# A change to a kernel

A Trainium2 kernel in Tile for eight cores. Each change is traced through the code before it is run; then its result is given, and at the end why.

## The kernel

This version passes the check below.

~~~python
import numpy as np
import ml_dtypes
import concourse.bass as bass
from concourse import mybir
from concourse.libnrt import PhysicalAddress, get_dma_mask_from_physical, logical_to_physical_core_id
F32 = mybir.dt.float32
BF = mybir.dt.bfloat16
U32 = mybir.dt.uint32
ALU = mybir.AluOpType
ACTF = mybir.ActivationFunctionType
AX = mybir.AxisListType
P = 128
NT = 8
D = 256
H = 16
HD = 16
FF = 1024
NR = 8
ALL = ("core_a", "core_b", "hbm")
def input_shard_spec():
    return {
        "L0_attn_x": (ALL, None, None),
        "L0_ffn_fc1_A": (None, "core_a", None),
        "L0_ffn_fc1_B": (None, None, ("core_b", "hbm")),
        "L0_ffn_fc2_A": (None, ALL, None),
    }
C_COS, C_SIN, C_ID, C_CAUSAL, C_BLK = 0, 128, 256, 384, 512
C_END = 512 + 136
K_IOTA, K_LT, K_RQ, K_I, K_ONE, K_NH = 0, 128, 192, 193, 194, 322
K_END = 323
def _tables():
    scale = float(HD ** (-0.25))
    half = HD // 2
    inv = (1.0 / np.float32(10000.0) ** (np.arange(half, dtype=np.float32) / np.float32(half))).astype(np.float32)
    fr = np.arange(NT * P, dtype=np.float32)[:, None] * inv[None, :]
    cos = np.cos(fr).astype(np.float32) * scale
    sin = np.sin(fr).astype(np.float32) * scale
    bt = np.zeros((P, C_END), np.float32)
    for t in range(NT):
        c, s = cos[t * P:(t + 1) * P], sin[t * P:(t + 1) * P]
        bt[:, C_COS + t * 16:C_COS + t * 16 + 16] = np.concatenate([c, c], 1)
        bt[:, C_SIN + t * 16:C_SIN + t * 16 + 16] = np.concatenate([-s, s], 1)
    bt[:, C_ID:C_ID + P] = np.eye(P)
    j, i = np.meshgrid(np.arange(P), np.arange(P), indexing="ij")
    bt[:, C_CAUSAL:C_CAUSAL + P] = (i >= j)
    for h in range(8):
        bt[h * 16:(h + 1) * 16, C_BLK + h * 17:C_BLK + (h + 1) * 17] = 1.0
    ft = np.zeros((P, K_END), np.float32)
    ft[:, K_IOTA:K_IOTA + P] = (np.arange(P) % 32)[None, :]
    ii = np.arange(P)
    ft[:, K_LT:K_LT + 64] = (np.arange(64)[None, :] < ii[:, None])
    ft[:, K_RQ] = ii // 32
    ft[:, K_I] = ii
    ft[:, K_ONE:K_ONE + P] = 1.0
    ft[:, K_NH] = -0.5
    return bt.astype(ml_dtypes.bfloat16), ft
def send(cc, arm, sem, every, cols, src):
    lg = arm.logical
    r = lg % NR
    phys = [logical_to_physical_core_id(lg - r + k, arm.node_id_4, trn_type="TRN2") for k in range(NR)]
    masks = [get_dma_mask_from_physical(p, phys[0]) for p in phys]
    dst = PhysicalAddress.from_phys(phys[0])
    cc.remote_dma(every[:, r, cols], src, remote_sem=sem, pid=dst.pnc, routing_id=dst.rid, dma_engine_mask=masks[r])
    if r == 0:
        cc.wait_inc(sem, sum(m.bit_count() for m in masks), acquire=[every[:, :, cols]])
def kernel(tc, ins, outs):
    nc = tc.nc
    x_d, wqkv_d, wout_d = ins["L0_attn_x"], ins["L0_attn_w_qkv"], ins["L0_attn_w_out"]
    a1_d, b1_d = ins["L0_ffn_fc1_A"], ins["L0_ffn_fc1_B"]
    a2_d, b2_d = ins["L0_ffn_fc2_A"], ins["L0_ffn_fc2_B"]
    lg = [ins["L0_ffn_fc1_logits"], ins["L0_ffn_fc2_logits"]]
    out = outs[0]
    bt_np, ft_np = _tables()
    bt_d = nc.inline_tensor(bt_np, name="ktab_bf")
    ft_d = nc.inline_tensor(ft_np, name="ktab_f32")
    with (
        tc.sbuf_pool(name="pers", bufs=1) as pp,
        tc.sbuf_pool(name="work", bufs=2) as wp,
        tc.psum_pool(name="ps", bufs=1) as ps,
    ):
        def S(shape, dt=F32, name="s_ps"):
            return ps.tile(shape, dt, name=name, tag="S", bufs=4)
        def T(shape, dt=BF, name="t_ps"):
            return ps.tile(shape, dt, name=name, tag="T", bufs=2)
        def M(shape, dt=F32, name="m_ps"):
            return ps.tile(shape, dt, name=name, tag="M", bufs=2)
        lrow = pp.tile([64, 2, 64], BF, name="lrow")
        lcolb = pp.tile([64, 2], BF, name="lcolb")
        ft = pp.tile([P, K_END], F32, name="ft")
        bt = pp.tile([P, C_END], BF, name="bt")
        x_sb = pp.tile([P, NT, D], BF, name="x_sb")
        wqkv = pp.tile([P, 2, 768], BF, name="wqkv")
        wout = pp.tile([P, 2, D], BF, name="wout")
        xv = x_d[0].rearrange("(t p) d -> p t d", p=P)
        for s in range(2):
            nc.gpsimd.dma_start(out=lrow[:, s, :], in_=lg[s].rearrange("(o k) -> o k", o=1).to_broadcast([64, 64]))
            nc.gpsimd.dma_start(out=lcolb[:, s:s + 1], in_=lg[s].rearrange("(k o) -> k o", o=1))
        nc.scalar.dma_start(out=bt[:], in_=bt_d[:, :])
        nc.sync.dma_start(out=x_sb[:, 0:4], in_=xv[:, 0:4])
        nc.scalar.dma_start(out=wqkv[:], in_=wqkv_d.rearrange("(a p) n -> p a n", p=P))
        nc.scalar.dma_start(out=ft[:], in_=ft_d[:, :])
        nc.sync.dma_start(out=x_sb[:, 4:8], in_=xv[:, 4:8])
        nc.sync.dma_start(out=wout[:], in_=wout_d.rearrange("(a p) n -> p a n", p=P))
        ident = bt[:, C_ID:C_ID + P]
        causal = bt[:, C_CAUSAL:C_CAUSAL + P]
        lcol = pp.tile([64, 2], F32, name="lcol")
        nc.vector.tensor_copy(out=lcol[:], in_=lcolb[:])
        nmax = pp.tile([64, 2], F32, name="nmax")
        nc.vector.tensor_reduce(out=nmax[:], in_=lrow[:], axis=AX.X, op=ALU.max, negate=True)
        gt = pp.tile([64, 2], F32, name="gt")
        eq = pp.tile([64, 2], F32, name="eq")
        rank = pp.tile([64, 2], F32, name="rank")
        ee = pp.tile([64, 2, 2], F32, name="ee")
        esel = pp.tile([64, 2], F32, name="esel")
        junk = pp.tile([64, 64], F32, name="junk")
        perm = pp.tile([64, 2, P], F32, name="perm")
        widx = []
        for s in range(2):
            nc.vector.tensor_scalar(out=junk[:], in0=lrow[:, s, :], scalar1=lcol[:, s:s + 1], scalar2=None,
                                    op0=ALU.is_gt, op1=ALU.add, accum_out=gt[:, s:s + 1])
            nc.vector.scalar_tensor_tensor(out=junk[:], in0=lrow[:, s, :], scalar=lcol[:, s:s + 1],
                                           in1=ft[0:64, K_LT:K_LT + 64], op0=ALU.is_equal, op1=ALU.mult,
                                           accum_out=eq[:, s:s + 1])
            nc.scalar.activation(out=ee[:, s, 1:2], in_=lcol[:, s:s + 1], func=ACTF.Exp, bias=nmax[:, s:s + 1])
            nc.vector.tensor_copy(out=ee[:, s, 0:1], in_=ft[0:64, K_I:K_I + 1])
        nc.vector.tensor_tensor(out=rank[:], in0=gt[:], in1=eq[:], op=ALU.add)
        for s in range(2):
            nc.vector.tensor_scalar(out=perm[:, s, :], in0=ft[0:64, K_IOTA:K_IOTA + P], scalar1=rank[:, s:s + 1],
                                    scalar2=None, op0=ALU.is_equal)
            nc.vector.scalar_tensor_tensor(out=esel[:, s:s + 1], in0=rank[:, s:s + 1], scalar=31.5,
                                           in1=ee[:, s, 1:2], op0=ALU.is_lt, op1=ALU.mult)
        for s in range(2):
            pi = M([P, 2], name="pi")
            nc.tensor.matmul(pi[:], lhsT=perm[:, s, :], rhs=ee[:, s, :], start=True, stop=True)
            psu = M([P, 1], name="psu")
            nc.tensor.matmul(psu[:], lhsT=ft[0:64, K_ONE:K_ONE + P], rhs=esel[:, s:s + 1], start=True, stop=True)
            idxa = pp.tile([32, 1], U32, name=f"idxa{s}")
            idxb = pp.tile([P, 1], U32, name=f"idxb{s}")
            rs = pp.tile([P, 1], F32, name=f"rs{s}")
            w = pp.tile([P, 1], F32, name=f"w{s}")
            nc.vector.tensor_copy(out=idxa[:], in_=pi[0:32, 0:1])
            nc.vector.tensor_scalar(out=idxb[:], in0=pi[:, 0:1], scalar1=4.0, scalar2=ft[:, K_RQ:K_RQ + 1],
                                    op0=ALU.mult, op1=ALU.add)
            nc.vector.reciprocal(out=rs[:], in_=psu[:])
            nc.vector.tensor_tensor(out=w[:], in0=pi[:, 1:2], in1=rs[:], op=ALU.mult)
            widx.append((idxa, idxb, w))
        abig, bbig = [], []
        RUN = 8192 - 48
        for s, (ad, bd) in enumerate(((a1_d, b1_d), (a2_d, b2_d))):
            idxa, idxb, w = widx[s]
            ab = pp.tile([P, 8192], BF, name=f"ab{s}")
            bb = pp.tile([P, 16, 256], BF, name=f"bb{s}")
            nc.gpsimd.indirect_dma_start(
                out=bb[:].rearrange("p a b -> p (a b)"), out_offset=None,
                in_=bd.rearrange("k (q r) f -> (k q) (r f)", q=4),
                in_offset=bass.IndirectOffsetOnAxis(ap=idxb[:, 0:1], axis=0))
            for rq in range(4):
                nc.gpsimd.indirect_dma_start(
                    out=ab[32 * rq:32 * rq + 32, 0:RUN], out_offset=None,
                    in_=ad.rearrange("k d r -> k (d r)"),
                    in_offset=bass.IndirectOffsetOnAxis(ap=idxa[:, 0:1], axis=0),
                    element_offset=rq * 16)
            abig.append(ab)
            bbig.append(bb)
        xT = pp.tile([P, 2, NT, P], BF, name="xT")
        qT = pp.tile([P, 2, 2, NT, P], BF, name="qT")
        kT = pp.tile([P, 2, NT, P], BF, name="kT")
        ktok = pp.tile([P, NT, D], BF, name="ktok")
        vaug = pp.tile([P, NT, H, 17], BF, name="vaug")
        nc.gpsimd.memset(vaug[:], 1.0)
        qx = [pp.tile([P, 2, D], BF, name=f"qx{i}") for i in range(2)]
        for q in qx:
            nc.gpsimd.memset(q[:], 0.0)
        def a1(t):
            xt_ps = T([P, 2, P], name="xt_ps")
            for a in range(2):
                nc.tensor.transpose(xt_ps[:, a, :], x_sb[:, t, a * P:(a + 1) * P], ident)
            nc.vector.tensor_copy(out=xT[:, :, t, :], in_=xt_ps[:])
            qk_ps = S([P, 512], name="qk_ps")
            v_ps = S([P, 256], name="v_ps")
            for a in range(2):
                nc.tensor.matmul(qk_ps[:], lhsT=xT[:, a, t, :], rhs=wqkv[:, a, 0:512], start=(a == 0), stop=(a == 1))
            for a in range(2):
                nc.tensor.matmul(v_ps[:], lhsT=xT[:, a, t, :], rhs=wqkv[:, a, 512:768], start=(a == 0), stop=(a == 1))
            qk = wp.tile([P, 512], BF, name="qk")
            nc.scalar.copy(out=qk[:], in_=qk_ps[:])
            nc.scalar.copy(out=vaug[:, t, :, 0:16], in_=v_ps[:].rearrange("p (h e) -> p h e", h=H))
            ta = wp.tile([P, 512], BF, name="ta")
            tb = wp.tile([P, 512], BF, name="tb")
            cosv = bt[:, C_COS + t * 16:C_COS + t * 16 + 16].unsqueeze(1).to_broadcast([P, 32, 16])
            nc.vector.tensor_tensor(out=ta[:].rearrange("p (h e) -> p h e", e=16),
                                    in0=qk[:].rearrange("p (h e) -> p h e", e=16), in1=cosv, op=ALU.mult)
            qk4 = qk[:].rearrange("p (h u e) -> p h u e", u=2, e=8)
            tb4 = tb[:].rearrange("p (h u e) -> p h u e", u=2, e=8)
            for u in range(2):
                sv = bt[:, C_SIN + t * 16 + u * 8:C_SIN + t * 16 + u * 8 + 8].unsqueeze(1).to_broadcast([P, 32, 8])
                nc.vector.tensor_tensor(out=tb4[:, :, u, :], in0=qk4[:, :, 1 - u, :], in1=sv, op=ALU.mult)
            tt = wp.tile([P, 512], BF, name="tt")
            nc.vector.tensor_tensor(out=tt[:], in0=ta[:], in1=tb[:], op=ALU.add)
            te = wp.tile([P, 512], BF, name="te")
            nc.scalar.activation(out=te[:], in_=tt[:], func=ACTF.Exp)
            t1 = wp.tile([P, 512], BF, name="t1")
            nc.vector.tensor_scalar(out=t1[:], in0=tt[:], scalar1=1.0, scalar2=None, op0=ALU.add)
            tu = wp.tile([P, 512], BF, name="tu")
            nc.vector.tensor_scalar(out=tu[:], in0=te[:], scalar1=1.0, scalar2=None, op0=ALU.min)
            q = qx[t % 2]
            for o in range(2):
                def ev(ap):
                    return ap.rearrange("p (g o e) -> p g o e", o=2, e=16)[:, :, o, :]
                nc.vector.tensor_tensor(out=ev(q[:, o, :]), in0=ev(t1[:, 0:256]), in1=ev(tu[:, 0:256]), op=ALU.max)
            nc.vector.tensor_tensor(out=ktok[:, t, :], in0=t1[:, 256:512], in1=tu[:, 256:512], op=ALU.max)
            tr = T([P, 6, P], name="tr_ps")
            for a in range(2):
                for o in range(2):
                    nc.tensor.transpose(tr[:, a * 2 + o, :], q[:, o, a * P:(a + 1) * P], ident)
                nc.tensor.transpose(tr[:, 4 + a, :], ktok[:, t, a * P:(a + 1) * P], ident)
            nc.vector.tensor_copy(out=qT[:, :, :, t, :].rearrange("p a o k -> p (a o) k"), in_=tr[:, 0:4, :])
            nc.scalar.copy(out=kT[:, :, t, :], in_=tr[:, 4:6, :])
        for t in range(NT):
            a1(t)
        x1 = pp.tile([P, NT, D], BF, name="x1")
        st_ps = M([P, 2, 136], name="st_ps")
        eps_nh = ft[:, K_NH:K_NH + 1]
        def rstd_of(src_ps, tagn):
            st6 = wp.tile([P, 6], F32, name="st6" + tagn)
            mv = wp.tile([P, 2], F32, name="mv" + tagn)
            ve = wp.tile([P, 1], F32, name="ve" + tagn)
            rstd = wp.tile([P, 1], F32, name="rstd" + tagn)
            nc.vector.bn_stats(out=st6[:], in_=src_ps)
            nc.vector.bn_aggr(out=mv[:], in_=st6[:])
            nc.gpsimd.tensor_scalar(out=ve[:], in0=mv[:, 1:2], scalar1=1e-5, scalar2=None, op0=ALU.add)
            nc.gpsimd.tensor_tensor(out=rstd[:], in0=ve[:], in1=eps_nh, op=ALU.pow)
            return mv, rstd
        def a2(t):
            if t > 0:
                st = wp.tile([P, 2, 136], BF, name="st")
                nc.vector.tensor_tensor(out=st[:], in0=st_ps[:],
                                        in1=bt[:, C_BLK:C_BLK + 136].unsqueeze(1).to_broadcast([P, 2, 136]), op=ALU.mult)
            sc = [S([P, 2, 2, P], name="sc") for _ in range(4)]
            for a in range(2):
                for g in range(4):
                    r = slice(32 * g, 32 * g + 32)
                    nc.tensor.matmul(sc[g][:, a, :, :], lhsT=kT[r, a, t, :], rhs=qT[r, a, :, t, :],
                                     start=(a == 0), stop=(a == 1), skip_group_check=True)
            sT = wp.tile([P, 4, 2, 2, P], BF, name="sT")
            for g in range(4):
                if g < 2:
                    nc.vector.tensor_tensor(
                        out=sT[:, g].rearrange("p a o k -> p (a o) k"), in0=sc[g][:].rearrange("p a o k -> p (a o) k"),
                        in1=causal.unsqueeze(1).to_broadcast([P, 4, P]), op=ALU.mult)
                else:
                    sr = wp.tile([P, 4, P], BF, name="sr")
                    nc.scalar.copy(out=sr[:], in_=sc[g][:].rearrange("p a o k -> p (a o) k"))
                    nc.gpsimd.affine_select(out=sT[:, g].rearrange("p a o k -> p (a o) k"), in_=sr[:],
                                            pattern=[[0, 4], [1, P]], compare_op=ALU.is_ge, fill=0.0, base=0,
                                            channel_multiplier=-1)
            o_ps = M([P, H, 17], name="o_ps")
            first = True
            if t > 0:
                for a in range(2):
                    for o in range(2):
                        nc.tensor.matmul(o_ps[:, a * 8:(a + 1) * 8, :], lhsT=qT[:, a, o, t, :], rhs=st[:, a, :],
                                         start=first, stop=False, skip_group_check=True)
                        first = False
            for g in range(4):
                for a in range(2):
                    for o in range(2):
                        h = a * 8 + 2 * g + o
                        last = (g == 3 and a == 1 and o == 1)
                        nc.tensor.matmul(o_ps[:, h, :], lhsT=sT[:, g, a, o, :], rhs=vaug[:, t, h, :],
                                         start=first, stop=last, skip_group_check=True)
                        first = False
            if t < NT - 1:
                for a in range(2):
                    nc.tensor.matmul(st_ps[:, a, :], lhsT=ktok[:, t, a * P:(a + 1) * P],
                                     rhs=vaug[:, t, a * 8:(a + 1) * 8, :],
                                     start=(t == 0 and a == 0), stop=True, skip_group_check=True)
            den = wp.tile([P, H], F32, name="den")
            rec = wp.tile([P, H], F32, name="rec")
            nc.vector.tensor_scalar(out=den[:], in0=o_ps[:, :, 16], scalar1=1e-6, scalar2=None, op0=ALU.max)
            nc.vector.reciprocal(out=rec[:], in_=den[:])
            ob = wp.tile([P, D], BF, name="ob")
            nc.vector.tensor_tensor(out=ob[:].rearrange("p (h e) -> p h e", e=16), in0=o_ps[:, :, 0:16],
                                    in1=rec[:].unsqueeze(2).to_broadcast([P, H, 16]), op=ALU.mult)
            ot_ps = T([P, 2, P], name="ot_ps")
            for a in range(2):
                nc.tensor.transpose(ot_ps[:, a, :], ob[:, a * P:(a + 1) * P], ident)
            oT = wp.tile([P, 2, P], BF, name="oT")
            nc.scalar.copy(out=oT[:], in_=ot_ps[:])
            y_ps = T([P, D], F32, name="y_ps")
            for a in range(2):
                nc.tensor.matmul(y_ps[:], lhsT=oT[:, a, :], rhs=wout[:, a, :], start=(a == 0), stop=False,
                                 skip_group_check=True)
            for a in range(2):
                nc.tensor.matmul(y_ps[:, a * P:(a + 1) * P], lhsT=xT[:, a, t, :], rhs=ident, start=False,
                                 stop=(a == 1), skip_group_check=True)
            mv, rstd = rstd_of(y_ps[:], "a")
            nc.vector.tensor_scalar(out=x1[:, t, :], in0=y_ps[:], scalar1=mv[:, 0:1], scalar2=rstd[:],
                                    op0=ALU.subtract, op1=ALU.mult)
        for t in range(NT):
            a2(t)
        wmine = pp.tile([P, 512], BF, name="wmine")
        wall = pp.tile([P, NR, 512], BF, name="wall")
        for s in range(2):
            w = widx[s][2]
            bbs = pp.tile([P, 16, 256], BF, name=f"bbs{s}")
            nc.vector.tensor_scalar(out=bbs[:], in0=bbig[s][:], scalar1=w[:], scalar2=None, op0=ALU.mult)
            w_ps = M([P, 256], name="w_ps")
            av = abig[s][:].rearrange("p (d r) -> p d r", r=64)
            for r in range(16):
                nc.tensor.matmul(w_ps[:], lhsT=av[:, :, r], rhs=bbs[:, r, :], start=(r == 0), stop=(r == 15))
            nc.scalar.copy(out=wmine[:, s * 256:(s + 1) * 256], in_=w_ps[:])
        with tc.collective(replica_groups=[list(range(NR))], shared_outs=[wall[:]], sems=1) as cc:
            (recv,) = cc.sems
            inc = cc.remote_dma_broadcast_einops(wall[:], wmine[:], remote_sem=recv, repeat="R p f -> S p R f")
            cc.wait_inc(recv, inc, acquire=[wall[:]])
        mine = pp.tile([P, NT, D], BF, name="mine")
        def ffn(t):
            x1t_ps = T([P, 2, P], name="x1t_ps")
            for a in range(2):
                nc.tensor.transpose(x1t_ps[:, a, :], x1[:, t, a * P:(a + 1) * P], ident)
            x1T = wp.tile([P, 2, P], BF, name="x1T")
            nc.vector.tensor_copy(out=x1T[:], in_=x1t_ps[:])
            hT = wp.tile([P, 8, P], BF, name="hT")
            for hf in range(2):
                h_ps = S([P, 4, P], name="h_ps")
                for j in range(4):
                    ft_i = hf * 4 + j
                    for a in range(2):
                        c0 = (ft_i % 2) * P
                        nc.tensor.matmul(h_ps[:, j, :], lhsT=wall[:, a * 4 + ft_i // 2, c0:c0 + P], rhs=x1T[:, a, :],
                                         start=(j == 0 and a == 0), stop=(a == 1), skip_group_check=True)
                nc.scalar.activation(out=hT[:, hf * 4:(hf + 1) * 4, :], in_=h_ps[:], func=ACTF.Gelu_apprx_tanh)
            y_ps = M([P, D], name="y2_ps")
            for f in range(8):
                nc.tensor.matmul(y_ps[:], lhsT=hT[:, f, :], rhs=wall[:, f, 256:512], start=(f == 0), stop=False,
                                 skip_group_check=True)
            for a in range(2):
                nc.tensor.matmul(y_ps[:, a * P:(a + 1) * P], lhsT=x1T[:, a, :], rhs=ident, start=False, stop=(a == 1),
                                 skip_group_check=True)
            mv, rstd = rstd_of(y_ps[:], "f")
            nc.vector.tensor_scalar(out=mine[:, t, :], in0=y_ps[:], scalar1=mv[:, 0:1], scalar2=rstd[:],
                                    op0=ALU.subtract, op1=ALU.mult)
        every = pp.tile([P, NR, NT * D], BF, name="every")
        nc.gpsimd.memset(every[:], 0.0)
        NP = 4
        TP = NT // NP
        with tc.collective(replica_groups=[list(range(NR))], shared_outs=[every[:]], sems=NP) as cc:
            for pc in range(NP):
                for t in range(pc * TP, (pc + 1) * TP):
                    ffn(t)
                cols = slice(pc * TP * D, (pc + 1) * TP * D)
                for arm in tc.SwitchCoreId([mybir.EngineType.Pool], n=256):
                    send(cc, arm, cc.sems[pc], every, cols, mine[:, pc * TP:(pc + 1) * TP, :].rearrange("p t d -> p (t d)"))
                for tt in range(TP):
                    t = pc * TP + tt
                    eng = nc.sync if tt % 2 == 0 else nc.scalar
                    eng.dma_start(out=out[:, t * P:(t + 1) * P, :].rearrange("r p d -> p r d"),
                                  in_=every[:, :, t * D:(t + 1) * D])
~~~

## The check

Each version is built for the chip and then run in the instruction-level simulator with its race detector on. The run must end, and the outputs must be finite and agree with the reference within bounds. A version can fail by a data race, a semaphore race, a deadlock, NaN or inf, wrong values, a read of memory that it has not written, or a refusal by the build. The simulator fills memory that was never written with NaN and refuses most reads of bytes that still belong to an earlier tile. Tile gives a tile its slot at its first write; tiles of one tag take their slots in the order in which the code first writes them, while other ready work may be reordered; a deadlock over slots is found when the kernel is built.

## Change 1, to the kernel above

~~~diff
--- before.py
+++ after.py
@@ -1,3 +1,4 @@
+import contextlib
 import numpy as np
 import ml_dtypes
 import concourse.bass as bass
@@ -73,17 +74,21 @@
     bt_np, ft_np = _tables()
     bt_d = nc.inline_tensor(bt_np, name="ktab_bf")
     ft_d = nc.inline_tensor(ft_np, name="ktab_f32")
+    ENG = mybir.EngineType
+    CH = [list(range(NR))]
     with (
         tc.sbuf_pool(name="pers", bufs=1) as pp,
-        tc.sbuf_pool(name="work", bufs=2) as wp,
+        tc.sbuf_pool(name="work", bufs=3) as wp,
         tc.psum_pool(name="ps", bufs=1) as ps,
+        contextlib.ExitStack() as es,
     ):
+        es.enter_context(tc.manual_schedule(engines={ENG.PE, ENG.Activation, ENG.DVE, ENG.Pool}))
         def S(shape, dt=F32, name="s_ps"):
             return ps.tile(shape, dt, name=name, tag="S", bufs=4)
-        def T(shape, dt=BF, name="t_ps"):
-            return ps.tile(shape, dt, name=name, tag="T", bufs=2)
-        def M(shape, dt=F32, name="m_ps"):
-            return ps.tile(shape, dt, name=name, tag="M", bufs=2)
+        def Y(shape, dt=F32, name="y_ps"):
+            return ps.tile(shape, dt, name=name, tag="Y", bufs=2)
+        def O(shape, dt=F32, name="o_ps"):
+            return ps.tile(shape, dt, name=name, tag="O", bufs=1)
         lrow = pp.tile([64, 2, 64], BF, name="lrow")
         lcolb = pp.tile([64, 2], BF, name="lcolb")
         ft = pp.tile([P, K_END], F32, name="ft")
@@ -92,99 +97,121 @@
         wqkv = pp.tile([P, 2, 768], BF, name="wqkv")
         wout = pp.tile([P, 2, D], BF, name="wout")
         xv = x_d[0].rearrange("(t p) d -> p t d", p=P)
+        nc.scalar.dma_start(out=bt[:], in_=bt_d[:, :])
+        nc.sync.dma_start(out=x_sb[:, 0:2], in_=xv[:, 0:2])
+        nc.scalar.dma_start(out=wqkv[:], in_=wqkv_d.rearrange("(a p) n -> p a n", p=P))
         for s in range(2):
-            nc.gpsimd.dma_start(out=lrow[:, s, :], in_=lg[s].rearrange("(o k) -> o k", o=1).to_broadcast([64, 64]))
-            nc.gpsimd.dma_start(out=lcolb[:, s:s + 1], in_=lg[s].rearrange("(k o) -> k o", o=1))
-        nc.scalar.dma_start(out=bt[:], in_=bt_d[:, :])
-        nc.sync.dma_start(out=x_sb[:, 0:4], in_=xv[:, 0:4])
-        nc.scalar.dma_start(out=wqkv[:], in_=wqkv_d.rearrange("(a p) n -> p a n", p=P))
+            nc.sync.dma_start(out=lrow[:, s, :], in_=lg[s].rearrange("(o k) -> o k", o=1).to_broadcast([64, 64]))
+            nc.sync.dma_start(out=lcolb[:, s:s + 1], in_=lg[s].rearrange("(k o) -> k o", o=1))
         nc.scalar.dma_start(out=ft[:], in_=ft_d[:, :])
-        nc.sync.dma_start(out=x_sb[:, 4:8], in_=xv[:, 4:8])
+        nc.sync.dma_start(out=x_sb[:, 2:8], in_=xv[:, 2:8])
         nc.sync.dma_start(out=wout[:], in_=wout_d.rearrange("(a p) n -> p a n", p=P))
         ident = bt[:, C_ID:C_ID + P]
         causal = bt[:, C_CAUSAL:C_CAUSAL + P]
+        every = pp.tile([P, NR, NT * D], BF, name="every")
+        vaug = pp.tile([P, NT, H, 17], BF, name="vaug")
+        qx = [pp.tile([P, 2, D], BF, name=f"qx{i}") for i in range(3)]
+        nc.gpsimd.memset(vaug[:, :, :, 16:17], 1.0)
+        for q in qx:
+            nc.gpsimd.memset(q[:], 0.0)
+        nc.vector.memset(every[:, 0:3], 0.0)
+        nc.gpsimd.memset(every[:, 3:6], 0.0)
+        for r in (6, 7):
+            nc.scalar.copy(out=every[:, r], in_=every[:, 0])
+        xT = pp.tile([P, 2, NT, P], BF, name="xT")
+        qT = pp.tile([P, 2, 2, NT, P], BF, name="qT")
+        kT = pp.tile([P, 2, NT, P], BF, name="kT")
+        ktok = pp.tile([P, NT, D], BF, name="ktok")
+        def xtr(t0, n):
+            for t in range(t0, t0 + n):
+                xt_ps = Y([P, 2, P], BF, name="xt_ps")
+                for a in range(2):
+                    nc.tensor.transpose(xt_ps[:, a, :], x_sb[:, t, a * P:(a + 1) * P], ident)
+                if t % 2 == 0:
+                    nc.vector.tensor_copy(out=xT[:, :, t, :], in_=xt_ps[:])
+                else:
+                    nc.scalar.copy(out=xT[:, :, t, :], in_=xt_ps[:])
         lcol = pp.tile([64, 2], F32, name="lcol")
-        nc.vector.tensor_copy(out=lcol[:], in_=lcolb[:])
         nmax = pp.tile([64, 2], F32, name="nmax")
-        nc.vector.tensor_reduce(out=nmax[:], in_=lrow[:], axis=AX.X, op=ALU.max, negate=True)
         gt = pp.tile([64, 2], F32, name="gt")
         eq = pp.tile([64, 2], F32, name="eq")
         rank = pp.tile([64, 2], F32, name="rank")
         ee = pp.tile([64, 2, 2], F32, name="ee")
         esel = pp.tile([64, 2], F32, name="esel")
-        junk = pp.tile([64, 64], F32, name="junk")
+        junk = pp.tile([64, 4, 64], F32, name="junk")
         perm = pp.tile([64, 2, P], F32, name="perm")
         widx = []
-        for s in range(2):
-            nc.vector.tensor_scalar(out=junk[:], in0=lrow[:, s, :], scalar1=lcol[:, s:s + 1], scalar2=None,
-                                    op0=ALU.is_gt, op1=ALU.add, accum_out=gt[:, s:s + 1])
-            nc.vector.scalar_tensor_tensor(out=junk[:], in0=lrow[:, s, :], scalar=lcol[:, s:s + 1],
-                                           in1=ft[0:64, K_LT:K_LT + 64], op0=ALU.is_equal, op1=ALU.mult,
-                                           accum_out=eq[:, s:s + 1])
-            nc.scalar.activation(out=ee[:, s, 1:2], in_=lcol[:, s:s + 1], func=ACTF.Exp, bias=nmax[:, s:s + 1])
-            nc.vector.tensor_copy(out=ee[:, s, 0:1], in_=ft[0:64, K_I:K_I + 1])
-        nc.vector.tensor_tensor(out=rank[:], in0=gt[:], in1=eq[:], op=ALU.add)
-        for s in range(2):
-            nc.vector.tensor_scalar(out=perm[:, s, :], in0=ft[0:64, K_IOTA:K_IOTA + P], scalar1=rank[:, s:s + 1],
-                                    scalar2=None, op0=ALU.is_equal)
-            nc.vector.scalar_tensor_tensor(out=esel[:, s:s + 1], in0=rank[:, s:s + 1], scalar=31.5,
-                                           in1=ee[:, s, 1:2], op0=ALU.is_lt, op1=ALU.mult)
-        for s in range(2):
-            pi = M([P, 2], name="pi")
-            nc.tensor.matmul(pi[:], lhsT=perm[:, s, :], rhs=ee[:, s, :], start=True, stop=True)
-            psu = M([P, 1], name="psu")
-            nc.tensor.matmul(psu[:], lhsT=ft[0:64, K_ONE:K_ONE + P], rhs=esel[:, s:s + 1], start=True, stop=True)
-            idxa = pp.tile([32, 1], U32, name=f"idxa{s}")
-            idxb = pp.tile([P, 1], U32, name=f"idxb{s}")
-            rs = pp.tile([P, 1], F32, name=f"rs{s}")
-            w = pp.tile([P, 1], F32, name=f"w{s}")
-            nc.vector.tensor_copy(out=idxa[:], in_=pi[0:32, 0:1])
-            nc.vector.tensor_scalar(out=idxb[:], in0=pi[:, 0:1], scalar1=4.0, scalar2=ft[:, K_RQ:K_RQ + 1],
-                                    op0=ALU.mult, op1=ALU.add)
-            nc.vector.reciprocal(out=rs[:], in_=psu[:])
-            nc.vector.tensor_tensor(out=w[:], in0=pi[:, 1:2], in1=rs[:], op=ALU.mult)
-            widx.append((idxa, idxb, w))
+        def topk_a():
+            nc.vector.tensor_copy(out=lcol[:], in_=lcolb[:])
+            nc.vector.tensor_reduce(out=nmax[:], in_=lrow[:], axis=AX.X, op=ALU.max, negate=True)
+            for s in range(2):
+                nc.scalar.activation(out=ee[:, s, 1:2], in_=lcol[:, s:s + 1], func=ACTF.Exp, bias=nmax[:, s:s + 1])
+                nc.vector.tensor_copy(out=ee[:, s, 0:1], in_=ft[0:64, K_I:K_I + 1])
+                nc.vector.tensor_scalar(out=junk[:, s], in0=lrow[:, s, :], scalar1=lcol[:, s:s + 1], scalar2=None,
+                                        op0=ALU.is_gt, op1=ALU.add, accum_out=gt[:, s:s + 1])
+                nc.vector.scalar_tensor_tensor(out=junk[:, 2 + s], in0=lrow[:, s, :], scalar=lcol[:, s:s + 1],
+                                               in1=ft[0:64, K_LT:K_LT + 64], op0=ALU.is_equal, op1=ALU.mult,
+                                               accum_out=eq[:, s:s + 1])
+            nc.vector.tensor_tensor(out=rank[:], in0=gt[:], in1=eq[:], op=ALU.add)
+            for s in range(2):
+                nc.vector.tensor_scalar(out=perm[:, s, :], in0=ft[0:64, K_IOTA:K_IOTA + P], scalar1=rank[:, s:s + 1],
+                                        scalar2=None, op0=ALU.is_equal)
+                nc.vector.scalar_tensor_tensor(out=esel[:, s:s + 1], in0=rank[:, s:s + 1], scalar=31.5,
+                                               in1=ee[:, s, 1:2], op0=ALU.is_lt, op1=ALU.mult)
+        def topk_b():
+            pi = O([P, 2, 4], name="pi")
+            for s in range(2):
+                nc.tensor.matmul(pi[:, s, 0:2], lhsT=perm[:, s, :], rhs=ee[:, s, :], start=True, stop=True)
+            for s in range(2):
+                nc.tensor.matmul(pi[:, s, 2:3], lhsT=ft[0:64, K_ONE:K_ONE + P], rhs=esel[:, s:s + 1], start=True,
+                                 stop=True)
+            for s in range(2):
+                idxa = pp.tile([32, 1], U32, name=f"idxa{s}")
+                idxb = pp.tile([P, 1], U32, name=f"idxb{s}")
+                rs = pp.tile([P, 1], F32, name=f"rs{s}")
+                w = pp.tile([P, 1], F32, name=f"w{s}")
+                nc.vector.tensor_copy(out=idxa[:], in_=pi[0:32, s, 0:1])
+                nc.vector.tensor_scalar(out=idxb[:], in0=pi[:, s, 0:1], scalar1=4.0, scalar2=ft[:, K_RQ:K_RQ + 1],
+                                        op0=ALU.mult, op1=ALU.add)
+                nc.vector.reciprocal(out=rs[:], in_=pi[:, s, 2:3])
+                nc.vector.tensor_tensor(out=w[:], in0=pi[:, s, 1:2], in1=rs[:], op=ALU.mult)
+                widx.append((idxa, idxb, w))
         abig, bbig = [], []
         RUN = 8192 - 48
-        for s, (ad, bd) in enumerate(((a1_d, b1_d), (a2_d, b2_d))):
-            idxa, idxb, w = widx[s]
-            ab = pp.tile([P, 8192], BF, name=f"ab{s}")
-            bb = pp.tile([P, 16, 256], BF, name=f"bb{s}")
-            nc.gpsimd.indirect_dma_start(
-                out=bb[:].rearrange("p a b -> p (a b)"), out_offset=None,
-                in_=bd.rearrange("k (q r) f -> (k q) (r f)", q=4),
-                in_offset=bass.IndirectOffsetOnAxis(ap=idxb[:, 0:1], axis=0))
-            for rq in range(4):
+        def gathers():
+            for s, (ad, bd) in enumerate(((a1_d, b1_d), (a2_d, b2_d))):
+                idxa, idxb, w = widx[s]
+                ab = pp.tile([P, 8192], BF, name=f"ab{s}")
+                bb = pp.tile([P, 16, 256], BF, name=f"bb{s}")
+                for rq in range(4):
+                    nc.gpsimd.indirect_dma_start(
+                        out=ab[32 * rq:32 * rq + 32, 0:RUN], out_offset=None,
+                        in_=ad.rearrange("k d r -> k (d r)"),
+                        in_offset=bass.IndirectOffsetOnAxis(ap=idxa[:, 0:1], axis=0),
+                        element_offset=rq * 16)
                 nc.gpsimd.indirect_dma_start(
-                    out=ab[32 * rq:32 * rq + 32, 0:RUN], out_offset=None,
-                    in_=ad.rearrange("k d r -> k (d r)"),
-                    in_offset=bass.IndirectOffsetOnAxis(ap=idxa[:, 0:1], axis=0),
-                    element_offset=rq * 16)
-            abig.append(ab)
-            bbig.append(bb)
-        xT = pp.tile([P, 2, NT, P], BF, name="xT")
-        qT = pp.tile([P, 2, 2, NT, P], BF, name="qT")
-        kT = pp.tile([P, 2, NT, P], BF, name="kT")
-        ktok = pp.tile([P, NT, D], BF, name="ktok")
-        vaug = pp.tile([P, NT, H, 17], BF, name="vaug")
-        nc.gpsimd.memset(vaug[:], 1.0)
-        qx = [pp.tile([P, 2, D], BF, name=f"qx{i}") for i in range(2)]
-        for q in qx:
-            nc.gpsimd.memset(q[:], 0.0)
-        def a1(t):
-            xt_ps = T([P, 2, P], name="xt_ps")
-            for a in range(2):
-                nc.tensor.transpose(xt_ps[:, a, :], x_sb[:, t, a * P:(a + 1) * P], ident)
-            nc.vector.tensor_copy(out=xT[:, :, t, :], in_=xt_ps[:])
+                    out=bb[:].rearrange("p a b -> p (a b)"), out_offset=None,
+                    in_=bd.rearrange("k (q r) f -> (k q) (r f)", q=4),
+                    in_offset=bass.IndirectOffsetOnAxis(ap=idxb[:, 0:1], axis=0))
+                abig.append(ab)
+                bbig.append(bb)
+        tmp = {}
+        def qkv(t):
             qk_ps = S([P, 512], name="qk_ps")
-            v_ps = S([P, 256], name="v_ps")
+            v_ps = Y([P, 256], name="v_ps")
             for a in range(2):
                 nc.tensor.matmul(qk_ps[:], lhsT=xT[:, a, t, :], rhs=wqkv[:, a, 0:512], start=(a == 0), stop=(a == 1))
             for a in range(2):
                 nc.tensor.matmul(v_ps[:], lhsT=xT[:, a, t, :], rhs=wqkv[:, a, 512:768], start=(a == 0), stop=(a == 1))
+            tmp["qkv", t] = (qk_ps, v_ps)
+        def evac(t):
+            qk_ps, v_ps = tmp.pop(("qkv", t))
             qk = wp.tile([P, 512], BF, name="qk")
             nc.scalar.copy(out=qk[:], in_=qk_ps[:])
             nc.scalar.copy(out=vaug[:, t, :, 0:16], in_=v_ps[:].rearrange("p (h e) -> p h e", h=H))
+            tmp["qk", t] = qk
+        def rope(t, pool_add):
+            qk = tmp.pop(("qk", t))
             ta = wp.tile([P, 512], BF, name="ta")
             tb = wp.tile([P, 512], BF, name="tb")
             cosv = bt[:, C_COS + t * 16:C_COS + t * 16 + 16].unsqueeze(1).to_broadcast([P, 32, 16])
@@ -196,54 +223,84 @@
                 sv = bt[:, C_SIN + t * 16 + u * 8:C_SIN + t * 16 + u * 8 + 8].unsqueeze(1).to_broadcast([P, 32, 8])
                 nc.vector.tensor_tensor(out=tb4[:, :, u, :], in0=qk4[:, :, 1 - u, :], in1=sv, op=ALU.mult)
             tt = wp.tile([P, 512], BF, name="tt")
-            nc.vector.tensor_tensor(out=tt[:], in0=ta[:], in1=tb[:], op=ALU.add)
+            (nc.gpsimd if pool_add else nc.vector).tensor_tensor(out=tt[:], in0=ta[:], in1=tb[:], op=ALU.add)
+            tmp["tt", t] = tt
+        def expo(t):
+            tt = tmp["tt", t]
             te = wp.tile([P, 512], BF, name="te")
             nc.scalar.activation(out=te[:], in_=tt[:], func=ACTF.Exp)
+            tmp["te", t] = te
+        def elu(t):
+            tt, te = tmp.pop(("tt", t)), tmp.pop(("te", t))
             t1 = wp.tile([P, 512], BF, name="t1")
             nc.vector.tensor_scalar(out=t1[:], in0=tt[:], scalar1=1.0, scalar2=None, op0=ALU.add)
             tu = wp.tile([P, 512], BF, name="tu")
             nc.vector.tensor_scalar(out=tu[:], in0=te[:], scalar1=1.0, scalar2=None, op0=ALU.min)
-            q = qx[t % 2]
+            q = qx[t % 3]
             for o in range(2):
                 def ev(ap):
                     return ap.rearrange("p (g o e) -> p g o e", o=2, e=16)[:, :, o, :]
                 nc.vector.tensor_tensor(out=ev(q[:, o, :]), in0=ev(t1[:, 0:256]), in1=ev(tu[:, 0:256]), op=ALU.max)
             nc.vector.tensor_tensor(out=ktok[:, t, :], in0=t1[:, 256:512], in1=tu[:, 256:512], op=ALU.max)
-            tr = T([P, 6, P], name="tr_ps")
+        def qktr(t):
+            q = qx[t % 3]
+            tr = S([P, 6, P], BF, name="tr_ps")
             for a in range(2):
                 for o in range(2):
                     nc.tensor.transpose(tr[:, a * 2 + o, :], q[:, o, a * P:(a + 1) * P], ident)
                 nc.tensor.transpose(tr[:, 4 + a, :], ktok[:, t, a * P:(a + 1) * P], ident)
+            tmp["tr", t] = tr
+        def trevac(t):
+            tr = tmp.pop(("tr", t))
             nc.vector.tensor_copy(out=qT[:, :, :, t, :].rearrange("p a o k -> p (a o) k"), in_=tr[:, 0:4, :])
             nc.scalar.copy(out=kT[:, :, t, :], in_=tr[:, 4:6, :])
-        for t in range(NT):
-            a1(t)
+        def ok(t):
+            return 0 <= t < NT
+        def a1_period(t):
+            if ok(t + 1):
+                qkv(t + 1)
+            if ok(t):
+                rope(t, t >= 4)
+                expo(t)
+            if ok(t - 1):
+                elu(t - 1)
+                qktr(t - 1)
+            if ok(t - 2):
+                trevac(t - 2)
+            if ok(t + 1):
+                evac(t + 1)
         x1 = pp.tile([P, NT, D], BF, name="x1")
-        st_ps = M([P, 2, 136], name="st_ps")
         eps_nh = ft[:, K_NH:K_NH + 1]
-        def rstd_of(src_ps, tagn):
-            st6 = wp.tile([P, 6], F32, name="st6" + tagn)
-            mv = wp.tile([P, 2], F32, name="mv" + tagn)
-            ve = wp.tile([P, 1], F32, name="ve" + tagn)
-            rstd = wp.tile([P, 1], F32, name="rstd" + tagn)
+        def ln_stats(key, src_ps):
+            st6 = wp.tile([P, 6], F32, name="st6")
+            mv = wp.tile([P, 2], F32, name="mv")
             nc.vector.bn_stats(out=st6[:], in_=src_ps)
             nc.vector.bn_aggr(out=mv[:], in_=st6[:])
+            tmp[key] = mv
+        def ln_rstd(key, neg):
+            mv = tmp[key]
+            ve = wp.tile([P, 1], F32, name="ve")
+            rstd = wp.tile([P, 1], F32, name="rstd")
             nc.gpsimd.tensor_scalar(out=ve[:], in0=mv[:, 1:2], scalar1=1e-5, scalar2=None, op0=ALU.add)
             nc.gpsimd.tensor_tensor(out=rstd[:], in0=ve[:], in1=eps_nh, op=ALU.pow)
-            return mv, rstd
-        def a2(t):
-            if t > 0:
-                st = wp.tile([P, 2, 136], BF, name="st")
-                nc.vector.tensor_tensor(out=st[:], in0=st_ps[:],
-                                        in1=bt[:, C_BLK:C_BLK + 136].unsqueeze(1).to_broadcast([P, 2, 136]), op=ALU.mult)
+            nmr = None
+            if neg:
+                nmr = wp.tile([P, 1], F32, name="nmr")
+                nc.vector.scalar_tensor_tensor(out=nmr[:], in0=mv[:, 0:1], scalar=-1.0, in1=rstd[:], op0=ALU.mult,
+                                               op1=ALU.mult)
+            tmp[key] = (mv, rstd, nmr)
+        def scores(t):
             sc = [S([P, 2, 2, P], name="sc") for _ in range(4)]
             for a in range(2):
                 for g in range(4):
                     r = slice(32 * g, 32 * g + 32)
                     nc.tensor.matmul(sc[g][:, a, :, :], lhsT=kT[r, a, t, :], rhs=qT[r, a, :, t, :],
                                      start=(a == 0), stop=(a == 1), skip_group_check=True)
+            tmp["sc", t] = sc
+        def masks(t):
+            sc = tmp.pop(("sc", t))
             sT = wp.tile([P, 4, 2, 2, P], BF, name="sT")
-            for g in range(4):
+            for g in (2, 0, 3, 1):
                 if g < 2:
                     nc.vector.tensor_tensor(
                         out=sT[:, g].rearrange("p a o k -> p (a o) k"), in0=sc[g][:].rearrange("p a o k -> p (a o) k"),
@@ -254,15 +311,31 @@
                     nc.gpsimd.affine_select(out=sT[:, g].rearrange("p a o k -> p (a o) k"), in_=sr[:],
                                             pattern=[[0, 4], [1, P]], compare_op=ALU.is_ge, fill=0.0, base=0,
                                             channel_multiplier=-1)
-            o_ps = M([P, H, 17], name="o_ps")
+            tmp["sT", t] = sT
+        def state(t):
+            if t == 0:
+                tmp["st_ps"] = ps.tile([P, 2, 136], F32, name="st_ps", tag="ST", bufs=1)
+            for a in range(2):
+                nc.tensor.matmul(tmp["st_ps"][:, a, :], lhsT=ktok[:, t, a * P:(a + 1) * P],
+                                 rhs=vaug[:, t, a * 8:(a + 1) * 8, :],
+                                 start=(t == 0 and a == 0), stop=True, skip_group_check=True)
+        def stmask(t):
+            st = wp.tile([P, 2, 136], BF, name="st")
+            nc.vector.tensor_tensor(out=st[:], in0=tmp["st_ps"][:],
+                                    in1=bt[:, C_BLK:C_BLK + 136].unsqueeze(1).to_broadcast([P, 2, 136]), op=ALU.mult)
+            tmp["st", t] = st
+        def pv(t):
+            o_ps = O([P, H, 17], name="o_ps")
             first = True
             if t > 0:
+                st = tmp.pop(("st", t))
                 for a in range(2):
                     for o in range(2):
                         nc.tensor.matmul(o_ps[:, a * 8:(a + 1) * 8, :], lhsT=qT[:, a, o, t, :], rhs=st[:, a, :],
                                          start=first, stop=False, skip_group_check=True)
                         first = False
-            for g in range(4):
+            sT = tmp.pop(("sT", t))
+            for g in (0, 2, 1, 3):
                 for a in range(2):
                     for o in range(2):
                         h = a * 8 + 2 * g + o
@@ -270,11 +343,9 @@
                         nc.tensor.matmul(o_ps[:, h, :], lhsT=sT[:, g, a, o, :], rhs=vaug[:, t, h, :],
                                          start=first, stop=last, skip_group_check=True)
                         first = False
-            if t < NT - 1:
-                for a in range(2):
-                    nc.tensor.matmul(st_ps[:, a, :], lhsT=ktok[:, t, a * P:(a + 1) * P],
-                                     rhs=vaug[:, t, a * 8:(a + 1) * 8, :],
-                                     start=(t == 0 and a == 0), stop=True, skip_group_check=True)
+            tmp["o", t] = o_ps
+        def onorm(t):
+            o_ps = tmp.pop(("o", t))
             den = wp.tile([P, H], F32, name="den")
             rec = wp.tile([P, H], F32, name="rec")
             nc.vector.tensor_scalar(out=den[:], in0=o_ps[:, :, 16], scalar1=1e-6, scalar2=None, op0=ALU.max)
@@ -282,45 +353,76 @@
             ob = wp.tile([P, D], BF, name="ob")
             nc.vector.tensor_tensor(out=ob[:].rearrange("p (h e) -> p h e", e=16), in0=o_ps[:, :, 0:16],
                                     in1=rec[:].unsqueeze(2).to_broadcast([P, H, 16]), op=ALU.mult)
-            ot_ps = T([P, 2, P], name="ot_ps")
-            for a in range(2):
-                nc.tensor.transpose(ot_ps[:, a, :], ob[:, a * P:(a + 1) * P], ident)
-            oT = wp.tile([P, 2, P], BF, name="oT")
-            nc.scalar.copy(out=oT[:], in_=ot_ps[:])
-            y_ps = T([P, D], F32, name="y_ps")
-            for a in range(2):
-                nc.tensor.matmul(y_ps[:], lhsT=oT[:, a, :], rhs=wout[:, a, :], start=(a == 0), stop=False,
+            tmp["ob", t] = ob
+        def otr(t):
+            ob = tmp.pop(("ob", t))
+            y = Y([P, 512], name="oy_ps")
+            for a in range(2):
+                nc.tensor.matmul(y[:, 256 + a * P:256 + (a + 1) * P], lhsT=ob[:, a * P:(a + 1) * P], rhs=ident,
+                                 start=True, stop=True, skip_group_check=True)
+            oT = wp.tile([P, 256], BF, name="oT")
+            nc.scalar.copy(out=oT[:], in_=y[:, 256:512])
+            tmp["y", t] = (y, oT)
+        def wo(t):
+            y, oT = tmp["y", t]
+            for a in range(2):
+                nc.tensor.matmul(y[:, 0:256], lhsT=oT[:, a * P:(a + 1) * P], rhs=wout[:, a, :], start=(a == 0), stop=False,
                                  skip_group_check=True)
             for a in range(2):
-                nc.tensor.matmul(y_ps[:, a * P:(a + 1) * P], lhsT=xT[:, a, t, :], rhs=ident, start=False,
+                nc.tensor.matmul(y[:, a * P:(a + 1) * P], lhsT=xT[:, a, t, :], rhs=ident, start=False,
                                  stop=(a == 1), skip_group_check=True)
-            mv, rstd = rstd_of(y_ps[:], "a")
-            nc.vector.tensor_scalar(out=x1[:, t, :], in0=y_ps[:], scalar1=mv[:, 0:1], scalar2=rstd[:],
-                                    op0=ALU.subtract, op1=ALU.mult)
-        for t in range(NT):
-            a2(t)
+        def x1norm(t):
+            mv, rstd, nmr = tmp.pop(("mva", t))
+            y, _ = tmp.pop(("y", t))
+            nc.scalar.activation(out=x1[:, t, :], in_=y[:, 0:256], func=ACTF.Identity, bias=nmr[:], scale=rstd[:])
+        def a2_period(t):
+            if ok(t):
+                state(t)
+                masks(t)
+            if ok(t - 1):
+                onorm(t - 1)
+            if ok(t + 1):
+                scores(t + 1)
+                if t >= 0:
+                    stmask(t + 1)
+            if ok(t - 2):
+                ln_stats(("mva", t - 2), tmp["y", t - 2][0][:, 0:256])
+                ln_rstd(("mva", t - 2), True)
+            if ok(t):
+                pv(t)
+            if ok(t - 1):
+                otr(t - 1)
+                wo(t - 1)
+            if ok(t - 2):
+                x1norm(t - 2)
         wmine = pp.tile([P, 512], BF, name="wmine")
         wall = pp.tile([P, NR, 512], BF, name="wall")
-        for s in range(2):
-            w = widx[s][2]
+        def bscale(s):
             bbs = pp.tile([P, 16, 256], BF, name=f"bbs{s}")
-            nc.vector.tensor_scalar(out=bbs[:], in0=bbig[s][:], scalar1=w[:], scalar2=None, op0=ALU.mult)
-            w_ps = M([P, 256], name="w_ps")
+            nc.vector.tensor_scalar(out=bbs[:], in0=bbig[s][:], scalar1=widx[s][2][:], scalar2=None, op0=ALU.mult)
+            tmp["bbs", s] = bbs
+        def compose(s):
+            bbs = tmp.pop(("bbs", s))
+            w_ps = Y([P, 256], name="w_ps")
             av = abig[s][:].rearrange("p (d r) -> p d r", r=64)
             for r in range(16):
                 nc.tensor.matmul(w_ps[:], lhsT=av[:, :, r], rhs=bbs[:, r, :], start=(r == 0), stop=(r == 15))
             nc.scalar.copy(out=wmine[:, s * 256:(s + 1) * 256], in_=w_ps[:])
-        with tc.collective(replica_groups=[list(range(NR))], shared_outs=[wall[:]], sems=1) as cc:
-            (recv,) = cc.sems
-            inc = cc.remote_dma_broadcast_einops(wall[:], wmine[:], remote_sem=recv, repeat="R p f -> S p R f")
-            cc.wait_inc(recv, inc, acquire=[wall[:]])
+        def wgather():
+            with tc.collective(replica_groups=CH, shared_outs=[wall[:]], sems=1) as cc:
+                (recv,) = cc.sems
+                inc = cc.remote_dma_broadcast_einops(wall[:], wmine[:], remote_sem=recv, repeat="R p f -> S p R f")
+                cc.wait_inc(recv, inc, acquire=[wall[:]])
         mine = pp.tile([P, NT, D], BF, name="mine")
-        def ffn(t):
-            x1t_ps = T([P, 2, P], name="x1t_ps")
+        def x1tr(t):
+            x1t_ps = O([P, 2, P], BF, name="x1t_ps")
             for a in range(2):
                 nc.tensor.transpose(x1t_ps[:, a, :], x1[:, t, a * P:(a + 1) * P], ident)
             x1T = wp.tile([P, 2, P], BF, name="x1T")
             nc.vector.tensor_copy(out=x1T[:], in_=x1t_ps[:])
+            tmp["x1T", t] = x1T
+        def ffn1(t):
+            x1T = tmp["x1T", t]
             hT = wp.tile([P, 8, P], BF, name="hT")
             for hf in range(2):
                 h_ps = S([P, 4, P], name="h_ps")
@@ -331,29 +433,71 @@
                         nc.tensor.matmul(h_ps[:, j, :], lhsT=wall[:, a * 4 + ft_i // 2, c0:c0 + P], rhs=x1T[:, a, :],
                                          start=(j == 0 and a == 0), stop=(a == 1), skip_group_check=True)
                 nc.scalar.activation(out=hT[:, hf * 4:(hf + 1) * 4, :], in_=h_ps[:], func=ACTF.Gelu_apprx_tanh)
-            y_ps = M([P, D], name="y2_ps")
+            tmp["hT", t] = hT
+        def ffn2(t):
+            x1T, hT = tmp.pop(("x1T", t)), tmp.pop(("hT", t))
+            y_ps = Y([P, D], name="y2_ps")
             for f in range(8):
                 nc.tensor.matmul(y_ps[:], lhsT=hT[:, f, :], rhs=wall[:, f, 256:512], start=(f == 0), stop=False,
                                  skip_group_check=True)
             for a in range(2):
                 nc.tensor.matmul(y_ps[:, a * P:(a + 1) * P], lhsT=x1T[:, a, :], rhs=ident, start=False, stop=(a == 1),
                                  skip_group_check=True)
-            mv, rstd = rstd_of(y_ps[:], "f")
+            tmp["y2", t] = y_ps
+        def fnorm(t):
+            y_ps = tmp.pop(("y2", t))
+            ln_stats(("mvf", t), y_ps[:])
+            ln_rstd(("mvf", t), False)
+            mv, rstd, _ = tmp.pop(("mvf", t))
             nc.vector.tensor_scalar(out=mine[:, t, :], in0=y_ps[:], scalar1=mv[:, 0:1], scalar2=rstd[:],
                                     op0=ALU.subtract, op1=ALU.mult)
-        every = pp.tile([P, NR, NT * D], BF, name="every")
-        nc.gpsimd.memset(every[:], 0.0)
-        NP = 4
-        TP = NT // NP
-        with tc.collective(replica_groups=[list(range(NR))], shared_outs=[every[:]], sems=NP) as cc:
-            for pc in range(NP):
-                for t in range(pc * TP, (pc + 1) * TP):
-                    ffn(t)
-                cols = slice(pc * TP * D, (pc + 1) * TP * D)
-                for arm in tc.SwitchCoreId([mybir.EngineType.Pool], n=256):
-                    send(cc, arm, cc.sems[pc], every, cols, mine[:, pc * TP:(pc + 1) * TP, :].rearrange("p t d -> p (t d)"))
-                for tt in range(TP):
-                    t = pc * TP + tt
-                    eng = nc.sync if tt % 2 == 0 else nc.scalar
-                    eng.dma_start(out=out[:, t * P:(t + 1) * P, :].rearrange("r p d -> p r d"),
+        PIECES = [(0, 2), (2, 2), (4, 2), (6, 1), (7, 1)]
+        def send_piece(cc, i):
+            t0, n = PIECES[i]
+            cols = slice(t0 * D, (t0 + n) * D)
+            for arm in tc.SwitchCoreId([ENG.Pool], n=256):
+                send(cc, arm, cc.sems[i], every, cols, mine[:, t0:t0 + n, :].rearrange("p t d -> p (t d)"))
+            for t in range(t0, t0 + n):
+                nc.sync.dma_start(out=out[:, t * P:(t + 1) * P, :].rearrange("r p d -> p r d"),
                                   in_=every[:, :, t * D:(t + 1) * D])
+        xtr(0, 2)
+        qkv(0)
+        topk_a()
+        evac(0)
+        xtr(2, 2)
+        topk_b()
+        xtr(4, 4)
+        gathers()
+        for t in range(0, NT + 2):
+            a1_period(t)
+            if t == NT - 1:
+                pass
+        cc2 = None
+        for t in range(-1, NT + 2):
+            a2_period(t)
+            if t == 1:
+                bscale(0)
+                compose(0)
+            if t == 2:
+                bscale(1)
+                compose(1)
+            if t == 3:
+                wgather()
+            if t == 6:
+                cc2 = es.enter_context(tc.collective(replica_groups=CH, shared_outs=[every[:]], sems=len(PIECES)))
+        nxt = 0
+        for t in range(-2, NT + 2):
+            if ok(t + 2):
+                x1tr(t + 2)
+            if ok(t + 1):
+                ffn1(t + 1)
+            if ok(t):
+                ffn2(t)
+            if ok(t - 1):
+                fnorm(t - 1)
+            if nxt < len(PIECES) and sum(PIECES[nxt]) <= t - 1:
+                send_piece(cc2, nxt)
+                nxt += 1
+        while nxt < len(PIECES):
+            send_piece(cc2, nxt)
+            nxt += 1
~~~

### Trace

1. The diff, hunk by hunk.
 - Header: `contextlib`, `manual_schedule` over PE, Activation, DVE and Pool; `work` bufs 2→3; PSUM tags S(4), Y(2), O(1), later ST(1).
 - Loads: logits move from gpsimd to sync; `x_sb` is split 0:2 and 2:8. `every`, `vaug` and three `qx` get memsets early, on several engines.
 - Top-k: `junk` gets four slices; one tile `pi` [P,2,4] replaces `pi` and `psu`.
 - Gathers: same copies, `ab` before `bb`.
 - a1 becomes `qkv/evac/rope/expo/elu/qktr/trevac`, pipelined; some adds run on Pool.
 - a2 becomes `scores/masks/state/stmask/pv/onorm/otr/wo/x1norm`; the output transpose becomes a matmul into half of the y bank; x1 is normalised on ScalarE.
 - Composition and wall gather move inside the a2 loop; cc2 is entered at t==6.
 - FFN becomes a four-stage pipeline; five pieces instead of four; output DMAs all on sync.

2. PSUM space: 4+2+1+1 = 8 banks. The largest tiles are `oy_ps` and `qk_ps` (512 fp32 = 2048 bytes each), `sc` (2·2·128·4 = 2048) and `h_ps` (4·128·4 = 2048). `tr_ps` is 6·128·2 = 1536. All fit a bank.

3. SBUF, bytes per partition. Persistent large tiles: lrow 256, ft 1292, bt 1296, x_sb 4096, wqkv 3072, wout 1024, xT 4096, qT 8192, kT 4096, ktok 4096, vaug 4352, qx 3072, junk 1024, perm 1024, ab 32768, bb 16384, bbs 16384, x1 4096, wmine 1024, wall 8192, mine 4096, every 32768: 156,700. Work tags: seven of 1024, st 544, sT 4096, sr 1024, ob, oT and x1T 512 each, hT 2048 = 16,416, times 3 = 49,248. Sum 205,948. Small tiles padded to 32 bytes add about 1,400, giving about 207,400. The Trainium skill gives about 208 KiB = 212,992 usable. It fits with about 5.5 KB over.

4. Logits on sync: does this need a cast? HWDGE cannot cast. The destination is BF, and `nc.vector.tensor_copy(out=lcol[:], in_=lcolb[:])` exists only to widen to F32, which a casting load would have made needless. The printed lines point to bf16 logits, though the dtype itself is not printed.

5. Initialisation. `vaug[:, :, :, 16:17]` is set to 1; columns 0:16 come from `evac(t)` for all eight t, before `pv` and `state`. `every` rows 0:3 are written by DVE, 3:6 by Pool, and 6 and 7 by `nc.scalar.copy(out=every[:, r], in_=every[:, 0])`: all eight rows. `qx` has three tiles, each memset, and `elu` fills the even and odd head columns of the two planes, leaving the zeros in place.

6. `pi`: do later `start=True` matmuls destroy earlier columns? Order: columns (0,0:2), (1,0:2), (0,2), (1,2). Each start clears written bits in the bank, not data, and none of these accumulates; each group stops before the next starts. Readers take columns 0, 1 and 2, all written. Column 3 is never read.

7. Y slots (2), in program order. Prologue: xt tiles are evacuated at once; `v_ps(0)` is read by `evac(0)` before `xtr(2,2)`. a1 period t: `v_ps(t+1)` is written and read within the period. a2 period t: y(t-2) is live until `x1norm(t-2)` at the end, and `otr(t-1)` takes the second slot: two live. After period 1, `compose(0)` takes `w_ps` beside y(0): two. In period 2 `otr(1)` comes while y(0) is still live. Would a strict rotation hand it y(0)'s slot? Slots come from a free pool, and `w_ps` has its last read, the `wmine` copy, before `otr(1)`, so that slot serves. After period 2, y(0) is gone, and `compose(1)` sits beside y(1). FFN: `ffn2(t)` beside y2(t-1), freed by `fnorm(t-1)`: two. No cycle.

8. S slots (4). a1 period t: tr(t-2), qk(t+1), tr(t-1): three live. At t=9 `trevac(7)` frees the last. a2: `masks(t)` reads all four sc(t) before `scores(t+1)` writes four new ones. FFN uses two per `ffn1`, read at once by Gelu.

9. O slot (1). `pi` is fully read in `topk_b`. o_ps(t) is written in period t; `onorm(t)` stands in period t+1 before `pv(t+1)`. `onorm(7)` is in period 8. Then each `x1t_ps` is copied immediately.

10. Work tags with three slots. x1T in FFN period t: x1T(t), x1T(t+1) and the new x1T(t+2): exactly three, since x1T(t-1) was last read in `ffn2(t-1)` one period before. hT has two live. tt and te have two. `mv`, `rstd` and `ve` are consumed close to their writes. st(t+1) and st(t): two.

11. Cross-engine cycles under fixed order, middle period t=4. PE: state(4), scores(5), pv(4), otr(3), wo(3). DVE: masks(4), onorm(3), stmask(5), stats(2), nmr(2). ACT: sr copies(4), oT(3), x1norm(2). Pool: selects(4), ve and rstd(2). scores(5) waits for masks(4), which need scores(4). pv(4) needs st(4) from period 3 and sT(4). otr(3) needs onorm(3), which needs pv(3). nmr(2) needs Pool after its selects, which need only the sr copies. Every edge points backward in code order.

12. State arithmetic. `stmask(t+1)` in period t follows `state(t)`, so it holds keys 0..t, as needed for tile t+1. At t=-1 it is skipped, and `pv(0)` takes no st. The extra `state(7)` reaches no reader. At t=0 only a=0 starts; a=1 finds clear bits and overwrites. state(t+1) writes after DVE's stmask read, a tracked dependency.

13. `pv` uses g order 0,2,1,3; `first` is the first issued and `last` is g=3, still the last issued. At t>0 the start covers heads 0..7 and clears the whole bank, so heads 8..15 overwrite first and accumulate after.

14. The shared y bank. `otr` writes 256:512 with two starts; ACT copies both to oT. `wo` starts on 0:256 and clears the bank bits. Could it run beside ACT's read, a bank collision? `wo` has `lhsT=oT[...]`, so it follows that copy. `bn_stats` on DVE then leads through mv, rstd and nmr to ACT's `x1norm`, so these two reads do not overlap. y·rstd − mean·rstd equals the old form. The fp32 product with `ident` gives ob transposed, correctly oriented for `wo`.

15. Collectives. `compose(1)` ends at t=2 and `wgather` comes at t=3, so both halves of `wmine` are written. Every core sends before it waits. `wall` is read only in FFN. cc2 closes before `manual_schedule`, since the exit stack unwinds in reverse. Pieces end at tiles 2, 4, 6, 7, 8 and are sent at t=3, 5, 7, 8, 9, when `fnorm` has done up to tile t-1. Each piece has its own semaphore, `cc.sems[i]`, five in all. Core 0's wait blocks only its own Pool, and the other cores' sends do not need it. The lines inside `manual_schedule` and the collective's entry are not printed.

16. Weighing: no fault is found. The riskiest new access is the shared oy bank, closed by `lhsT=oT[:, a * P:(a + 1) * P]`; next is Y's two-slot fit with `w_ps`, closed by the `wmine` copy preceding `otr(1)`. What remains is the unseen builder behaviour under a manual schedule, where a slot deadlock would be the likeliest failure. The forecast is a pass.

Verdict before the run: it passes the check (chance of passing: 77 in 100).

### Result

The version passed the check.

## Why change 1 passed

A near version read memory that it had not written, or went out of bounds:

~~~text
concourse.bass_interp.WorkerFailure: Worker process crashed during simulation: 3 (exit code 1), 4 (exit code 1), 7 (exit code 1)
Worker 3 raised RuntimeError: Attempt to read data for sbuf tensor every_122 (id: 13) accessed memory that's partially uninitialized
(The other workers' errors are in this exception's `raised`, and on stderr.)
~~~

From that version to this one:

~~~diff
--- before.py
+++ after.py
@@ -116,5 +116,7 @@
             nc.gpsimd.memset(q[:], 0.0)
         nc.vector.memset(every[:, 0:3], 0.0)
-        nc.gpsimd.memset(every[:, 3:4], 0.0)
+        nc.gpsimd.memset(every[:, 3:6], 0.0)
+        for r in (6, 7):
+            nc.scalar.copy(out=every[:, r], in_=every[:, 0])
         xT = pp.tile([P, 2, NT, P], BF, name="xT")
         qT = pp.tile([P, 2, 2, NT, P], BF, name="qT")
~~~

The line that could most easily have broken is the output copy `in_=every[:, :, t * D:(t + 1) * D]`. It stands outside the `tc.SwitchCoreId` arms, so all eight cores issue it. `send` always targets `PhysicalAddress.from_phys(phys[0])`, and only `r == 0` declares the wait. Remote data therefore fills `every` on core 0 alone. On the other seven cores the local initialisation is the only writer, and the copy reads all eight rows there.

This version covers them all: `nc.vector.memset(every[:, 0:3], 0.0)`, `nc.gpsimd.memset(every[:, 3:6], 0.0)`, and for r in (6, 7) `nc.scalar.copy(out=every[:, r], in_=every[:, 0])`, whose source row the DVE memset writes.

The near version initialised rows 0:3 and 3:4, leaving rows 4 to 7 unwritten on cores other than 0. Its message fits: worker 3 read `every_122`, "partially uninitialized", and workers 3, 4 and 7 crashed. The message names no reading instruction, but in the printed code of that version the output copy is the only read of `every`.

The kernel before the change was protected by `nc.gpsimd.memset(every[:], 0.0)`. The deciding rule, that memory must be written before it is read, comes from the check and the message; the writer and reader sets come from the code.

On a chip. No chip run of this version is shown, and a pass in the simulator leaves that open.

The trace in hindsight. Step 5 decided it by counting "all eight rows", but neither it nor step 15 says why they matter: cores 1 to 7 read rows that nobody sends them. Step 16 ranks the oy bank and Y slots as riskiest instead.

Step 15 is false in "Core 0's wait blocks only its own Pool": a default `cc.wait_inc` executes nothing and holds no engine. Later accesses to `every[:, :, cols]` wait for the count, and on cores 1 to 7 the join after the arms pads the count, so no remote data is needed there.

The recounted byte totals and the slot, period and piece counts hold. Step 4 rested on the unprinted logits dtype, and steps 15 and 16 on unseen builder behaviour; the pass settles those doubts for the build and the simulator only.

To carry over. When a whole-buffer memset is split among engines, count the rows covered against the reader on every core, above all on cores that receive no remote data yet run the same output copy.
